# Expert and attention weight loads re-timed around the first token scatter, with the high/low weight splits redistributed over ScalarE, VectorE and GpSimd

A Trainium2 kernel in raw Bass, reviewed for correctness before it was run.

## The reference

~~~python
import numpy as np
import jax
import jax.numpy as jnp
def _softmax(x, axis=-1):
    return jax.nn.softmax(x, axis=axis)
def _gelu(x):
    return jax.nn.gelu(x, approximate=True)
def _silu(x):
    return jax.nn.silu(x)
def _sigmoid(x):
    return jax.nn.sigmoid(x)
def _layernorm(x, axis=-1, eps=1e-05):
    m = jnp.mean(x, axis=axis, keepdims=True)
    v = jnp.var(x, axis=axis, keepdims=True)
    return (x - m) / jnp.sqrt(v + eps)
def _scatter_add(tgt, idx, src, axis=0):
    return tgt.at[idx].add(src)
def _segment_sum(src, seg, n):
    return jax.ops.segment_sum(src, seg, n)
kernel_name = 'mk_macaron_d1_jaxref_r8_33ad34'
def setup_inputs(seed: int=0):
    np.random.seed(seed)
    _w = jnp.asarray
    def _L0_attn_setup():
        import jax, jax.numpy as jnp
        import numpy as np
        D_MODEL = 256
        NUM_HEADS = 16
        HEAD_DIM = D_MODEL // NUM_HEADS
        SCALE = HEAD_DIM ** (-0.5)
        ALPHA = 1.0
        key = jax.random.key(seed)
        ks = jax.random.split(key, 9)
        B, T = (2, 256)
        s = 0.02
        w = lambda k: jax.random.normal(k, (D_MODEL, D_MODEL), jnp.float32) * s
        b = lambda k: jax.random.normal(k, (D_MODEL,), jnp.float32) * s
        return {'x': jax.random.normal(ks[0], (B, T, D_MODEL), jnp.float32), 'q_w': w(ks[1]), 'q_b': b(ks[2]), 'k_w': w(ks[3]), 'k_b': b(ks[4]), 'v_w': w(ks[5]), 'v_b': b(ks[6]), 'o_w': w(ks[7]), 'o_b': b(ks[8])}
    _L0_attn_in = _L0_attn_setup()
    def _L0_ffn_setup():
        import jax, jax.numpy as jnp
        import numpy as np
        TOPK = 2
        NORM_TOPK = True
        SCALE = 1.0
        EPS = 1e-09
        key = jax.random.key(seed)
        ks = jax.random.split(key, 9)
        h, i, E = (256, 128, 16)
        std = 0.02
        return {'x': jax.random.normal(ks[0], (1, 256, h), jnp.float32), 'Wr': jax.random.normal(ks[1], (E, h), jnp.float32) * std, 'bias': jnp.zeros((E,), jnp.float32), 'Wg': jax.random.normal(ks[2], (E, h, i), jnp.float32) * std, 'Wu': jax.random.normal(ks[3], (E, h, i), jnp.float32) * std, 'Wd': jax.random.normal(ks[4], (E, i, h), jnp.float32) * std, 'sWg': jax.random.normal(ks[5], (h, i), jnp.float32) * std, 'sWu': jax.random.normal(ks[6], (h, i), jnp.float32) * std, 'sWd': jax.random.normal(ks[7], (i, h), jnp.float32) * std}
    _L0_ffn_in = _L0_ffn_setup()
    _d = {'L0_attn_x': _L0_attn_in['x'], 'L0_attn_q_w': _L0_attn_in['q_w'], 'L0_attn_q_b': _L0_attn_in['q_b'], 'L0_attn_k_w': _L0_attn_in['k_w'], 'L0_attn_k_b': _L0_attn_in['k_b'], 'L0_attn_v_w': _L0_attn_in['v_w'], 'L0_attn_v_b': _L0_attn_in['v_b'], 'L0_attn_o_w': _L0_attn_in['o_w'], 'L0_attn_o_b': _L0_attn_in['o_b'], 'L0_ffn_Wr': _L0_ffn_in['Wr'], 'L0_ffn_bias': _L0_ffn_in['bias'], 'L0_ffn_Wg': _L0_ffn_in['Wg'], 'L0_ffn_Wu': _L0_ffn_in['Wu'], 'L0_ffn_Wd': _L0_ffn_in['Wd'], 'L0_ffn_sWg': _L0_ffn_in['sWg'], 'L0_ffn_sWu': _L0_ffn_in['sWu'], 'L0_ffn_sWd': _L0_ffn_in['sWd']}
    _x0 = _d['L0_attn_x']
    _d['L0_attn_x'] = jax.random.normal(jax.random.fold_in(jax.random.key(seed), 1), (2, 512, 256), dtype=_x0.dtype)
    del _x0
    return _d
def reference(L0_attn_x, L0_attn_q_w, L0_attn_q_b, L0_attn_k_w, L0_attn_k_b, L0_attn_v_w, L0_attn_v_b, L0_attn_o_w, L0_attn_o_b, L0_ffn_Wr, L0_ffn_bias, L0_ffn_Wg, L0_ffn_Wu, L0_ffn_Wd, L0_ffn_sWg, L0_ffn_sWu, L0_ffn_sWd):
    def _L0_attn_ref(x, q_w, q_b, k_w, k_b, v_w, v_b, o_w, o_b):
        import jax, jax.numpy as jnp
        import numpy as np
        D_MODEL = 256
        NUM_HEADS = 16
        HEAD_DIM = D_MODEL // NUM_HEADS
        SCALE = HEAD_DIM ** (-0.5)
        ALPHA = 1.0
        B, T, D = x.shape
        H, HD = (NUM_HEADS, HEAD_DIM)
        def proj_split(w, bias):
            y = x @ w.T + bias
            return y.reshape(B, T, H, HD).transpose(0, 2, 1, 3).reshape(B * H, T, HD)
        Q = proj_split(q_w, q_b)
        K = proj_split(k_w, k_b)
        V = proj_split(v_w, v_b)
        S = jnp.einsum('hid,hjd->hij', K, Q) * SCALE
        idx = jnp.arange(T)
        delta = idx[:, None] - idx[None, :]
        decay = jnp.where(delta < 0, 0.0, -delta.astype(jnp.float32) ** ALPHA)
        S = jnp.where(delta < 0, -jnp.inf, S) + decay
        C = jax.nn.softmax(S, axis=-1)
        attn = jnp.einsum('hij,hjd->hid', C, V)
        attn = attn.reshape(B, H, T, HD).transpose(0, 2, 1, 3).reshape(B, T, D)
        return attn @ o_w.T + o_b
    def _L0_ffn_ref(x, Wr, bias, Wg, Wu, Wd, sWg, sWu, sWd):
        import jax, jax.numpy as jnp
        import numpy as np
        TOPK = 2
        NORM_TOPK = True
        SCALE = 1.0
        EPS = 1e-09
        b, s, h = x.shape
        E = Wr.shape[0]
        xt = x.reshape(b * s, h)
        logits = xt @ Wr.T + bias
        probs = jax.nn.softmax(logits, axis=-1)
        topk_val, topk_idx = jax.lax.top_k(probs, TOPK)
        if NORM_TOPK:
            w = topk_val / (jnp.sum(topk_val, axis=-1, keepdims=True) + EPS)
        else:
            w = topk_val
        w = w * SCALE
        g = jnp.einsum('th,ehi->tei', xt, Wg)
        u = jnp.einsum('th,ehi->tei', xt, Wu)
        y = jnp.einsum('tei,eih->teh', jax.nn.silu(g) * u, Wd)
        oh = jax.nn.one_hot(topk_idx, E, dtype=x.dtype)
        routed = jnp.einsum('tke,tk,teh->th', oh, w, y)
        shared = jax.nn.silu(xt @ sWg) * (xt @ sWu) @ sWd
        return (routed + shared).reshape(b, s, h)
    x = L0_attn_x
    x = x + 0.5 * _L0_ffn_ref(_layernorm(x, axis=-1), L0_ffn_Wr, L0_ffn_bias, L0_ffn_Wg, L0_ffn_Wu, L0_ffn_Wd, L0_ffn_sWg, L0_ffn_sWu, L0_ffn_sWd)
    x = x + _L0_attn_ref(_layernorm(x, axis=-1), L0_attn_q_w, L0_attn_q_b, L0_attn_k_w, L0_attn_k_b, L0_attn_v_w, L0_attn_v_b, L0_attn_o_w, L0_attn_o_b)
    x = x + 0.5 * _L0_ffn_ref(_layernorm(x, axis=-1), L0_ffn_Wr, L0_ffn_bias, L0_ffn_Wg, L0_ffn_Wu, L0_ffn_Wd, L0_ffn_sWg, L0_ffn_sWu, L0_ffn_sWd)
    return x
_drawn_inputs = setup_inputs
def setup_inputs(seed=0):
    import zlib
    import numpy as np
    out = dict(_drawn_inputs(seed))
    spreads = {'L0_ffn_bias': (0.0, 0.8)}
    factors = {'L0_attn_q_w': 8.0,
     'L0_attn_q_b': 64.0,
     'L0_attn_k_w': 8.0,
     'L0_attn_k_b': 22.548,
     'L0_attn_v_b': 8.0,
     'L0_attn_o_b': 2.954,
     'L0_ffn_Wr': 7.39,
     'L0_ffn_Wg': 6.784,
     'L0_ffn_Wu': 6.694,
     'L0_ffn_Wd': 6.69,
     'L0_ffn_sWg': 4.845,
     'L0_ffn_sWu': 4.753,
     'L0_ffn_sWd': 4.769}
    for name, (base, spread) in spreads.items():
        noise = np.random.default_rng([zlib.crc32(name.encode()), seed]).standard_normal(out[name].shape)
        drawn = base * np.exp(spread * noise) if base else spread * noise
        out[name] = jnp.asarray(drawn.astype(out[name].dtype))
    for name, factor in factors.items():
        out[name] = (out[name] * factor).astype(out[name].dtype)
    return out
~~~

## The kernel before

This version passed the check below.

Parts that the change does not touch are left out, as marked.

~~~python
from contextlib import ExitStack
import concourse.bass as bass
from concourse import mybir
ALU = mybir.AluOpType
ACT = mybir.ActivationFunctionType
AX = mybir.AxisListType
F32 = mybir.dt.float32
F32R = mybir.dt.float32r
BF16 = mybir.dt.bfloat16
F16 = mybir.dt.float16
I32 = mybir.dt.int32
U32 = mybir.dt.uint32
P = 128
NEG = -3.0e38
def macaron_kernel(nc, x, q_w, k_w, v_w, o_w, qk_b, v_b, o_b, r_w, r_b, experts, masks, out):
    B, SEQ, D = x.shape
    E = experts.shape[0] - 1
    F = experts.shape[2] // 6
    N = B * SEQ
    NT = N // P
    KT = D // P
    NP_ = NT // 2
    H, HD = 16, 16
    QT = SEQ // P
    NB = (2 * N + E * (P - 1)) // P
    G = 4
    NG = B * H // G
    RING = 4
    PEEL = 5
    EPS_LN, EPS_TOP = 1e-5, 1e-9
    WE = KT * 2 * F + D
    GU = 2 * F
    XW = D + 1
    NOWHERE = 1 << 29
    STK = 6 * HD
    STM = STK + 2
    STD = STM + 3
    VW = HD + 1
# ... lines 39 to 41 left out
    slots_x = nc.dram_tensor("slots_x", (NB * P, XW), F32, kind="Internal").ap()
    results = nc.dram_tensor("results", (2 * 2 * N, D), F32, kind="Internal").ap()
    parts_d = nc.dram_tensor("parts_d", (2, KT, B, 3, P, SEQ), BF16, kind="Internal").ap()
    with ExitStack() as ctx:
        def sb(name, shape, dt=F32, to=ctx):
            return to.enter_context(nc.sbuf_tensor(name, shape, dt))
        def sem(name):
            return ctx.enter_context(nc.semaphore(name))
        bank = [ctx.enter_context(nc.psum_tensor(f"bank{i}", [P, 512], F32)) for i in range(8)]
# ... lines 51 to 70 left out
        eps = sb("eps", [P, 1])
        dec = sb("dec", [P, SEQ + 1])
        dec_b = dec[:, SEQ:SEQ + 1]
        dec_d = sb("dec_d", [P, P], BF16)
        rows_k = sb("rows_k", [3, SEQ], BF16)
# ... lines 76 to 100 left out
        r0 = ExitStack()
        wa_raw = [sb(f"wa_raw{j}", [P, KT, D], F32, r0) for j in "qkv"]
        r0.close()
        wa_l = [sb(f"wa{j}_l", [P, KT, D], F32R, r1) for j in "qkv"]
# ... lines 105 to 162 left out
        V = sb("V", [P, NT, H * VW + 16])
        s_x = [sem(f"s_x{r}") for r in range(NP_)]
        s_small = sem("s_small")
        s_const = sem("s_const")
# ... lines 167 to 182 left out
        s_lt = sem("s_lt")
        s_lr = sem("s_lr")
        s_lg = sem("s_lg")
        s_ex = sem("s_ex")
        s_oh = sem("s_oh")
        s_cnt = sem("s_cnt")
        s_rk = sem("s_rk")
        s_slot = sem("s_slot")
        s_bex = sem("s_bex")
        s_sc = [sem(f"s_sc{i}") for i in range(4)]
        s_to = sem("s_to")
        s_xb = [sem(f"s_xb{i}") for i in range(RING)]
        s_xt = sem("s_xt")
        s_xth = sem("s_xth")
        s_xtl = sem("s_xtl")
        s_gu = sem("s_gu")
        s_sg = sem("s_sg")
        s_hm = sem("s_hm")
        s_ht = sem("s_ht")
        s_hth = sem("s_hth")
        s_htl = sem("s_htl")
        s_y = sem("s_y")
        s_ysh = sem("s_ysh")
        s_ye = sem("s_ye")
        s_yi = sem("s_yi")
        s_ys = [sem(f"s_ys{i}") for i in range(RING)]
        s_yg = [sem(f"s_yg{i}") for i in range(NT)]
        s_cm0 = sem("s_cm0")
        s_cmb = sem("s_cmb")
        s_was = [sem(f"s_was{i}") for i in range(3)]
        s_wah = sem("s_wah")
        s_wap = sem("s_wap")
        s_qkb = sem("s_qkb")
        s_vone = sem("s_vone")
        s_msk = sem("s_msk")
        s_row = sem("s_row")
        s_dec = sem("s_dec")
        s_resb = sem("s_resb")
        s_qk = sem("s_qk")
        s_ph = sem("s_ph")
        s_pr = sem("s_pr")
        s_pm = sem("s_pm")
        s_pl = sem("s_pl")
        s_pd = [sem(f"s_pd{i}") for i in range(8)]
        s_vp = sem("s_vp")
        s_v = sem("s_v")
        s_stk = [sem(f"s_stk{i}") for i in range(3)]
        s_s = sem("s_s")
        s_max = sem("s_max")
        s_nm = sem("s_nm")
        s_mt = sem("s_mt")
        s_mts = sem("s_mts")
        s_mr = [sem(f"s_mr{i}") for i in range(2)]
        s_st = sem("s_st")
        s_exp = sem("s_exp")
        s_pv = sem("s_pv")
        s_ot = sem("s_ot")
        s_otr = sem("s_otr")
        s_att = sem("s_att")
        s_wos = sem("s_wos")
        s_wo = sem("s_wo")
        s_o = sem("s_o")
        s_res2 = sem("s_res2")
        s_out = sem("s_out")
        order = [E] + list(range(E))
        POOL_LOWS = range(2, 11)
        VEC_LOWS = [q for q in range(E + 1) if q not in POOL_LOWS]
        NJ = NT + NB
        behind = {0: (3, 0), 2: (3, 384), 1: (4, 0)}
        off = [512, 1024, 896]
        LEAD = 6
        s_bank = [0, 1, 5]
        o_bank = [(5, 1), (2, 3)]
        NH = B * H
        NS_CONST = 19
        def three(eng, to, xs, ws, ins):
            terms = [(k, a, b) for k in range(KT) for a, b in ((0, 0), (0, 1), (1, 0))] if ins is None else ins
            for i, (k, a, b) in enumerate(terms):
                mm = eng.matmul(to, xs(k, a), ws(k, b), start=i == 0, stop=i == len(terms) - 1)
            return mm
        turns = [(n, r) for n in (0, 1) for r in range(NT // 2)]
        turns += [(2, 0), (2, 1), (3, 0), (3, 1), (2, 2), (2, 3), (3, 2), (3, 3)]
        def number(n, r):
            return turns.index((n, r)) + 1
        def turn_bank(n, r):
            return bank[r % 2 + (2 if n == 3 and r < 2 else 0)]
        def turned(n, r, i):
            to, at = (xo, 2 * P * r) if n == 2 and r < 2 else (xnT, 2 * P * r)
            return to[i][:, :, at:at + 2 * P]
        def back(q, r, k):
            return q + (r - k) // RING, (r - k) % RING
        def over_blocks(step):
            for b in range(NB + 3):
                step(b, [0 <= b - k < NB for k in range(4)])
        block = ctx.enter_context(nc.Block())
        @block.sync
        def _(sp):
            def load_x(r):
                sp.dma_start(res[:, 2 * r:2 * r + 2, :], x_v[:, 2 * r:2 * r + 2, :]).then_inc(s_x[r], 16)
            def load_expert(q):
                sp.dma_start(w_raw[:, order[q], :], experts[order[q]]).then_inc(s_w[q], 16)
            for r in range(NP_):
                load_x(r)
            sp.dma_start(rw_s[:], r_w).then_inc(s_small, 16)
            sp.dma_start(rb[:], r_b.partition_broadcast(P)).then_inc(s_small, 16)
            sp.dma_start(qkb[:], qk_b).then_inc(s_small, 16)
            sp.dma_start(vb[:], v_b.partition_broadcast(P)).then_inc(s_small, 16)
            sp.dma_start(ob[:], o_b.partition_broadcast(P)).then_inc(s_small, 16)
            at = SEQ + 1
            sp.dma_start(masks_s[:, 0:P], masks[:, at:at + P]).then_inc(s_msk, 16)
            sp.dma_start(masks_s[0:3, P:P + SEQ], masks[0:3, at + P:at + P + SEQ]).then_inc(s_msk, 16)
            sp.dma_start(masks_s[32:37, P:P + SEQ], masks[3:8, at + P:at + P + SEQ]).then_inc(s_msk, 16)
            for q in range(3):
                load_expert(q)
            sp.dma_start(dec[:], masks[:, 0:at]).then_inc(s_msk, 16)
            for q in range(3, 11):
                load_expert(q)
            sp.wait_ge(s_zero, 3)
            sp.dma_start(slots_x.rearrange("(p a) d -> p a d", p=P),
                         zeros[:, None, :].to_broadcast([P, NB, XW])).then_inc(s_fill, 16)
            for q in range(11, E + 1):
                load_expert(q)
            for j, w in enumerate((q_w, k_w, v_w)):
                sp.dma_start(wa_raw[j][:], w).then_inc(s_was[j], 16)
            def blocks(f):
                def load(q, r):
                    sp.dma_start(xb[r][:], slots_x[bass.ds((q * RING + r) * P, P), :]).then_inc(s_xb[r], 16)
                def step(q, r):
                    sp.wait_ge(s_xt, q * RING + (r + f * NB + 1))
                    sp.wait_ge(s_yi, q * RING + (r + f * NB + 1))
                    load(q + 1, r)
                for i in range(4):
                    sp.wait_ge(s_sc[i], 16 * NT // 2 * (f + 1))
                for b in range(RING):
                    load(0, b)
                with sp.Fori(0, NB // RING - 1) as n:
                    for r in range(RING):
                        step(n, r)
                for r in range(NB % RING):
                    step(NB // RING - 1, r)
            def load_results(f):
                for r in range(RING):
                    sp.wait_ge(s_ys[r], 16 * ((NB - r + RING - 1) // RING) * (f + 1))
                rows_v = results.rearrange("(f k t p) d -> f t p k d", f=2, k=2, p=P)
                for t in range(NT):
                    sp.dma_start(yg[t][:], rows_v[f, t]).then_inc(s_yg[t], 16)
            def attention():
                def store_parts(it):
                    sp.wait_ge(s_pl, it + 1)
                    c, m, op = it // 4, it // 2 % 2, it % 2
                    sp.dma_start(parts_d[op, m, c].rearrange("i p t -> p i t"), part[it % 5][:])\
                        .then_inc(s_pd[it], 16)
                def load_stacks(g):
                    c, hg = g // 4, g % 4
                    for it in (4 * c + hg // 2 * 2, 4 * c + hg // 2 * 2 + 1):
                        sp.wait_ge(s_pd[it], 16)
                    if g == 0:
                        sp.wait_ge(s_cmb, NT)
                    if g >= 3:
                        sp.wait_ge(s_st, 3 * G * (g - 2))
                    for op, stk in ((1, stk_k), (0, stk_q)):
                        row = 0
                        for a, n in ((0, 3), (1, 2), (2, 1)):
                            src = parts_d[op, hg // 2, c].rearrange("i (d h) t -> d i h t", d=HD)
                            src = src[:, :, hg % 2 * G:(hg % 2 + 1) * G, :].rearrange("d i h t -> d i (h t)")
                            src = src[:, a:a + 1, :].to_broadcast([HD, n, G * SEQ]) if op else src[:, 0:n, :]
                            dst = stk[g % 3][row:row + n * HD, :, :].rearrange("p h t -> p (h t)")
                            sp.dma_start(dst, src).then_inc(s_stk[g % 3], 16)
                            row += n * HD
                def decay_rows(i):
                    for to, own in ((stk_k[i][STM:STD, :, :], rows_k), (stk_q[i][STK:STD, :, :], rows_q)):
                        n = own.shape[0]
                        sp.dma_start(to, own[:, None, :].to_broadcast([n, G, SEQ])).then_inc(s_dec, 16)
                def store_maxima(g):
                    sp.wait_ge(s_mts, g + 1)
                    dst = stk_k[g % 3][STK:STM, :, :].rearrange("a u (i t) -> a (u i) t", t=P)
                    sp.dma_start(dst, mT[g % 2][:]).then_inc(s_mr[g % 2], 16)
                for it in (0, 1):
                    store_parts(it)
                load_stacks(0)
                for it in (2, 3, 4):
                    store_parts(it)
                load_stacks(1)
                sp.wait_ge(s_row, 3)
                for i in range(3):
                    decay_rows(i)
                for it in (5, 6, 7):
                    store_parts(it)
                load_stacks(2)
# ... lines 372 to 387 left out
        def _(pool):
# ... lines 389 to 418 left out
            def scatter(f):
                for k in range(2):
                    for half in range(2):
                        tiles = range(half * NT // 2, (half + 1) * NT // 2)
                        if k:
                            pool.wait_ge(s_sc[half], 16 * len(tiles) * (f + 1))
                        elif half == 0:
                            pool.wait_ge(s_xn, NP_ * (2 * f + 1))
                        pool.tensor_copy(xn[:, tiles[0]:tiles[-1] + 1, D].bitcast(I32),
                                         to_row[:, 2 * f + k, tiles[0]:tiles[-1] + 1]).then_inc(s_to, 1)
                        pool.wait_ge(s_to, 4 * f + 2 * k + half + 1)
                        pool.wait_ge(s_slot, 2 * f + k + 1)
                        if f == 0 and k == 0 and half == 0:
                            pool.wait_ge(s_fill, 16)
                        for t in tiles:
                            where = bass.IndirectOffsetOnAxis(ap=slot[:, k, t:t + 1], axis=0)
                            pool.indirect_dma_start(slots_x, where, xn[:, t, :], None)\
                                .then_inc(s_sc[2 * k + half], 16)
            def scatter_results(f):
                def step(b, live):
# ... lines 439 to 442 left out
                        c = b - 3
                        pool.wait_ge(s_ye, f * NB + c + 1)
                        pool.wait_ge(s_yi, f * NB + c + 1)
                        where = bass.IndirectOffsetOnAxis(ap=yi[c % (2 * RING)][:], axis=0)
                        pool.indirect_dma_start(results, where, ysb[c % RING][:], None, bounds_check=4 * N - 1,
                                                oob_is_err=False).then_inc(s_ys[c % RING], 16)
                over_blocks(step)
            pool.memset(V[:], 1.0).then_inc(s_vone, 1)
            pool.wait_ge(s_small, 80)
            pool.tensor_scalar(qkb[:, 0, :], qkb[:, 0, :], HD ** -0.5, None, ALU.mult).then_inc(s_qkb, 1)
            for q in POOL_LOWS:
                split_low(q)
            scatter(0)
            scatter_results(0)
            for it in range(8):
                pool.wait_ge(s_pm, it + 1)
                pool.tensor_tensor(part[it % 5][:, 2, :], pq[it % 2][:], part[it % 5][:, 1, :], ALU.subtract)\
                    .then_inc(s_pl, 1)
            for t in range(NT):
                pool.tensor_tensor(res[:, t, :], res[:, t, :], ob[:], ALU.add).then_inc(s_resb, 1)
            for it in range(3, 8):
                pool.wait_ge(s_pd[it], 16)
            raw = wo_raw[:]
            pool.dma_start(raw, o_w).then_inc(s_wos, 16)
            pool.wait_ge(s_wos, 16)
            link(pool.tensor_copy(wo[0][:], raw))
            pool.tensor_tensor(wo[1][:], raw, wo[0][:].bitcast(F32), ALU.subtract).then_inc(s_wo, 1)
            scatter(1)
            scatter_results(1)
        @block.scalar
        def _(act):
            loads = [0]
            def load_table(func):
                act.activation(warm[:, loads[0]:loads[0] + 1], eps[:], func)
                loads[0] += 1
            def split_high(q):
                act.wait_ge(s_w[q], 16)
                act.activation(wh[:, order[q], :], w_raw[:, order[q], :], ACT.Copy).then_inc(s_whi, 1)
            def deviation(n, r):
                act.wait_ge(s_mv, NP_ * n + r + 1)
                act.activation(dev[:, 2 * r:2 * r + 2], mv[:, 2 * r:2 * r + 2, 1], ACT.Sqrt, bias=eps[:])\
                    .then_inc(s_dev, 1)
            def turn_high(n, r):
                act.wait_ge(s_tr, number(n, r))
                src = turn_bank(n, r)[:].rearrange("p (k t) -> p k t", k=KT)
                act.activation(turned(n, r, 0), src, ACT.Copy).then_inc(s_thi, 1)
            def hidden(j, par, first):
                act.wait_ge(s_gu, j + 1)
                if not first:
                    act.wait_ge(s_hm, j - 1)
                act.activation(sg[par][:], bank[2 + par][:, 0:F], ACT.Silu).then_inc(s_sg, 1)
            def hidden_high(j, par, first):
                act.wait_ge(s_ht, j + 1)
                if not first:
                    act.wait_ge(s_y, j - 1)
                act.activation(hT[par][0][:], bank[4 + par][:, 0:P], ACT.Copy).then_inc(s_hth, 1)
            def logits_out(f, i):
                act.wait_ge(s_rt, 2 * f + i + 1)
                act.activation(lgT[:, i * 512:(i + 1) * 512], bank[4 + i][0:E, :], ACT.Copy).then_inc(s_lt, 1)
            def ffn(f):
                load_table(ACT.Exp)
                act.wait_ge(s_lg, f + 1)
                act.activation(pr[:], lg[:], ACT.Exp).then_inc(s_ex, 1)
                load_table(ACT.Silu)
                if f == 0:
                    for q in range(NP_ + 2, E + 1):
                        split_high(q)
                for i in range(NT + 2):
                    if i < NT:
                        hidden(f * NJ + i, (f * NJ + i) % 2, i < 2 and not f)
                    if 0 <= i - 1 < NT:
                        hidden_high(f * NJ + i - 1, (f * NJ + i - 1) % 2, i - 1 < 2 and not f)
                if f == 0:
                    act.wait_ge(s_msk, 64)
                    act.activation(dec_d[:], masks_s[:, 0:P], ACT.Copy).then_inc(s_row, 1)
                    act.activation(rows_k[:], masks_s[0:3, P:P + SEQ], ACT.Copy).then_inc(s_row, 1)
                    act.activation(rows_q[:], masks_s[32:37, P:P + SEQ], ACT.Copy).then_inc(s_row, 1)
                    for j in range(3):
                        act.wait_ge(s_was[j], 16)
                        act.activation(wa[j][0][:], wa_raw[j][:], ACT.Copy, scale=1.0 if j else HD ** -0.5)\
                            .then_inc(s_wah, 1)
                def step(b, live):
                    j = f * NJ + NT + b
                    if live[0]:
                        act.wait_ge(s_xt, f * NB + b + 1)
                        if b < 2:
                            act.wait_ge(s_gu, j - 1)
                        act.activation(xT[b % 2][0][:], bank[b % 2][:, 0:D].rearrange("p (k t) -> p k t", k=KT),
                                       ACT.Copy).then_inc(s_xth, 1)
                    if live[1]:
                        hidden(j - 1, (j - 1) % 2, False)
                    if live[2]:
                        hidden_high(j - 2, j % 2, False)
                over_blocks(step)
            act.wait_ge(s_zero, 2)
            load_table(ACT.Sqrt)
            for r in range(NP_ + 2):
                if r < NP_:
                    deviation(0, r)
                if r == 2:
                    act.wait_ge(s_small, 80)
                    act.activation(rw[0][:], rw_s[:], ACT.Copy).then_inc(s_rw, 1)
                if r >= 2:
                    turn_high(0, r - 2)
                    split_high(r - 2)
            for q in (NP_, NP_ + 1):
                split_high(q)
            for i in range(2):
                logits_out(0, i)
            ffn(0)
            def part_high(it):
                m, op = it // 2 % 2, it % 2
                act.wait_ge(s_qk, it + 1)
                if it >= 5:
                    act.wait_ge(s_pd[it - 5], 16)
                act.activation(part[it % 5][:, 0, :], bank[2 + it % 2][:], ACT.Identity, bias=qkb[:, op, m:m + 1])\
                    .then_inc(s_ph, 1)
            load_table(ACT.Sqrt)
            act.wait_ge(s_qkb, 1)
            for r in range(3):
                deviation(1, r)
                if r < 2:
                    turn_high(1, r)
            def part_middle(it):
                act.wait_ge(s_pr, it + 1)
                act.activation(part[it % 5][:, 1, :], pq[it % 2][:], ACT.Copy).then_inc(s_pm, 1)
            part_high(0)
            for it in (1, 2):
                part_high(it)
                part_middle(it - 1)
            deviation(1, 3)
            part_high(3)
            part_middle(2)
            for r in (2, 3):
                turn_high(1, r)
            part_middle(3)
            part_high(4)
            for it in range(5, 8):
                part_high(it)
                part_middle(it - 1)
            part_middle(7)
            load_table(ACT.Exp)
            def out_of_v(g):
                act.wait_ge(s_pv, g + 1)
                if g >= 2:
                    act.wait_ge(s_otr, g - 1)
                if g == 0:
                    for it in range(3, 8):
                        act.wait_ge(s_pd[it], 16)
                act.activation(osb[g % 2][:], bank[6][:], ACT.Copy).then_inc(s_ot, 1)
            act.wait_ge(s_msk, 64)
            for n in range(NH):
                for i, (a, b) in enumerate(((0, 512), (512, 1024), (1024, 1280))):
                    act.wait_ge(s_st, 3 * n + i + 1)
                    if n >= 6 and i == 0:
                        act.wait_ge(s_pv, (n - 6) // G + 1)
                    act.activation(ct[n % 6][:, a:b], bank[2 + i][:, 0:b - a], ACT.Exp, bias=dec_b if i else 0.0)\
                        .then_inc(s_exp, 1)
                if n % G == 2 and n > G:
                    out_of_v(n // G - 1)
                if n - (NH - LEAD) in (0, 1):
                    turn_high(2, n - (NH - LEAD))
            load_table(ACT.Sqrt)
            for r in range(2):
                deviation(2, r)
            out_of_v(NG - 1)
            for turn in turns[10:14]:
                turn_high(*turn)
            logits_out(1, 0)
            for r in (2, 3):
                deviation(2, r)
            for r in (2, 3):
                turn_high(3, r)
            logits_out(1, 1)
            ffn(1)
        @block.tensor
        def _(pe):
            def turn(n, r):
                if r >= 2 and n < 2:
                    pe.wait_ge(s_tlo, number(n, r - 2))
                for k in range(KT):
# ... lines 624 to 654 left out
            def ffn(f):
# ... lines 656 to 671 left out
                for i in range(NT + 2):
                    j = f * NJ + i
                    if i < NT:
                        gate_up(j, j % 2, f == 0 and i < 2, rows(i), w_s)
                    if 0 <= i - 1 < NT:
                        hidden_turn(j - 1, (j - 1) % 2, f == 0 and i - 1 < 2)
                    if 0 <= i - 2 < NT:
                        if i - 2 >= 2:
# ... lines 680 to 682 left out
                if f == 0:
                    pe.wait_ge(s_wlo_v, len(VEC_LOWS))
                    pe.wait_ge(s_wlo_p, len(POOL_LOWS))
                whl = [w[:].rearrange("p e n -> p (e n)") for w in (wh, wl)]
                at = {}
                pe.wait_ge(s_bex, f + 1)
                def step(b, live):
                    j, n = f * NJ + NT + b, f * NB + b
                    if b % RING == 0 and b < NB:
                        regs = [pe.alloc_register(f"expert{f}_{i}") for i in range(b, min(b + RING, NB))]
                        pe.load(regs, bexi[0:1, b:b + len(regs)])
                        for i, reg in enumerate(regs):
                            at[b + i] = pe.snap(reg, donate=True, min_val=0, max_val=(E - 1) * WE)
                    if live[0]:
                        pe.wait_ge(s_xb[b % RING], 16 * (f * ((NB - b % RING + RING - 1) // RING) + b // RING + 1))
                        if b < 2 and f:
                            pe.wait_ge(s_xtl, n - 1)
                        for k in range(KT):
# ... lines 701 to 703 left out
                    if live[1]:
                        pe.wait_ge(s_xtl, n)
                        gate_up(j - 1, (j - 1) % 2, b - 1 >= 2, lambda k, a: xT[(b - 1) % 2][a][:, k, :],
                                lambda k, c: whl[c][:, bass.ds(at[b - 1] + k * GU, GU)])
                    if live[2]:
                        hidden_turn(j - 2, j % 2, b - 2 >= 2)
                    if live[3]:
                        if f or b >= 5:
                            pe.wait_ge(s_ye, n - 4)
                        down(j - 3, (j - 3) % 2, lambda c: whl[c][:, bass.ds(at[b - 3] + KT * GU, D)])
                over_blocks(step)
            pe.wait_ge(s_const, 1)
            for r in range(NP_):
                pe.wait_ge(s_xn, r + 1)
                turn(0, r)
            pe.wait_ge(s_rw, 2)
            pe.wait_ge(s_const, 2)
            for r in range(NP_):
                logits(0, r)
            for i in range(2):
# ... lines 724 to 737 left out
            def score(n, i):
                g, u, num = n // G, n % G, QT * n + QT - 1 - i
                if n % G == 0 and i == QT - 1:
                    pe.wait_ge(s_stk[g % 3], 96 * (g // 3 + 1))
                if num >= 3:
# ... lines 743 to 745 left out
            def scores_t(n, i):
                g, u = n // G, n % G
                if n % G == 0 and i == 0:
                    pe.wait_ge(s_mr[g % 2], 16 * (g // 2 + 1))
                if n >= 1:
# ... lines 751 to 759 left out
                else:
                    for j, (b, at) in behind.items():
                        if b == 2 + i:
                            mm = pe.matmul(bank[b][:, at:at + SEQ - (j + 1) * P], q[:, u, j * P:(j + 1) * P],
                                           k[:, u, (j + 1) * P:SEQ], start=True, stop=True)
                mm.then_inc(s_st, 1)
# ... lines 766 to 771 left out
            def times_v(g, j, behind_it):
                c, hg = g // 4, g % 4
                if (j, behind_it) == (0, False):
                    pe.wait_ge(s_exp, 3 * G * (g + 1))
                    if g >= 1:
                        pe.wait_ge(s_ot, g)
                lo, hi, at = ((j + 1) * P, SEQ, off[j]) if behind_it else (j * P, (j + 1) * P, j * P)
                for u in range(G):
                    n, h = G * g + u, G * hg + u
                    mm = pe.matmul(bank[6][32 * u:32 * u + 32, lo:hi], V[:, c * QT + j, h * VW:h * VW + 32],
                                   ct[n % 6][:, at:at + hi - lo], start=j == 0, stop=not behind_it,
                                   skip_group_check=True)
                if j == QT - 1:
# ... lines 785 to 795 left out
            for r in range(2):
                pe.wait_ge(s_xn, NP_ + r + 1)
                turn(1, r)
            pe.wait_ge(s_wap, 3)
            pe.wait_ge(s_tlo, NP_ + 2)
            for it in range(4):
                qk_product(it)
            for r in (2, 3):
                pe.wait_ge(s_xn, NP_ + r + 1)
                turn(1, r)
            v_products(range(QT))
            pe.wait_ge(s_tlo, 2 * NP_)
            for it in (4, 5):
                qk_product(it)
# ... lines 810 to 825 left out
            for n in range(G - LEAD, NH + G):
# ... lines 827 to 829 left out
                for i in range(QT):
                    if 0 <= ahead < NH:
                        score(ahead, QT - 1 - i)
                    if 0 <= n < NH and i:
                        scores_t(n, i - 1)
                    if i == 1 and ahead % G == 0 and G <= ahead <= NH:
                        maxima_turn(ahead // G - 1)
                    if n >= G:
                        for j, behind_it in v_steps.get((n % G, i), ()):
                            times_v(n // G - 1, j, behind_it)
                if n == NH + 3:
                    pe.wait_ge(s_xn, 2 * NP_ + 1)
                    turn(3, 0)
                if n % G == 3 and n > G:
                    out_turn(n // G - 1)
                if n == NH - LEAD:
# ... lines 846 to 849 left out
                if n == NH - LEAD + 2:
                    pe.wait_ge(s_tlo, 2 * NP_ + 2)
                    pe.wait_ge(s_wo, 1)
                    project(0)
                    project(1)
                if n == NH - LEAD + 4:
                    project(2)
                    project(3)
            pe.wait_ge(s_xn, 2 * NP_ + 2)
            turn(3, 1)
            for r in (2, 3):
# ... lines 861 to 870 left out
            for r in (2, 3):
                pe.wait_ge(s_xn, 2 * NP_ + r + 1)
                turn(3, r)
            for r in (2, 3):
# ... lines 875 to 878 left out
        def _(dve):
# ... lines 880 to 897 left out
            def normal_rows(n, r):
                dve.wait_ge(s_dev, NP_ * n + r + 1)
                link(dve.reciprocal(rstd[:, 2 * r:2 * r + 2], dev[:, 2 * r:2 * r + 2]))
                for t in (2 * r, 2 * r + 1):
# ... lines 902 to 976 left out
            def ffn(f):
                route(f)
                for i in range(NT + 3):
                    j = f * NJ + i
                    if i < NT:
                        times_up(j, j % 2, f == 0 and i < 2)
                    if 0 <= i - 1 < NT:
                        hidden_low(j - 1, (j - 1) % 2)
                    if 0 <= i - 3 < NT:
                        dve.wait_ge(s_y, j - 2)
                        dve.scalar_tensor_tensor(out=res[:, i - 3, :], in0=bank[6 + (j - 3) % 2][:, 0:D], scalar=0.5,
                                                 in1=res[:, i - 3, :], op0=ALU.mult, op1=ALU.add).then_inc(s_ysh, 1)
                    if f == 0 and i + 2 < len(VEC_LOWS):
                        split_low(i + 2)
                if f == 0:
                    for j in range(3):
                        dve.wait_ge(s_wah, j + 1)
                        dve.scalar_tensor_tensor(out=wa[j][1][:], in0=wa_raw[j][:], scalar=1.0 if j else HD ** -0.5,
                                                 in1=wa[j][0][:].bitcast(F32), op0=ALU.mult, op1=ALU.subtract)\
                            .then_inc(s_wap, 1)
# ... lines 997 to 1026 left out
            def router_low():
                dve.wait_ge(s_small, 80)
                dve.wait_ge(s_rw, 1)
                dve.tensor_tensor(rw[1][:], rw_s[:], rw[0][:].bitcast(F32), ALU.subtract).then_inc(s_rw, 1)
            for r in range(NP_ + 2):
                if r < NP_:
                    loaded(r)
                    statistics(r)
                if 1 <= r <= NP_:
                    normal_rows(0, r - 1)
                if r == NP_:
                    router_low()
                if r >= 2:
# ... lines 1040 to 1051 left out
            def v_rows(tiles):
                for t in tiles:
                    dve.wait_ge(s_vp, t + 1)
                    to = V[:, t, 0:H * VW].rearrange("p (h w) -> p h w", w=VW)[:, :, 0:HD]
                    dve.tensor_tensor(to, bank[4 + t % 2 * 2][:, 0:D].rearrange("p (h w) -> p h w", w=HD),
                                      vb[:].rearrange("p (h w) -> p h w", w=HD), ALU.add).then_inc(s_v, 1)
            combine(0, 0)
# ... lines 1059 to 1083 left out
            def maximum(n, i):
# ... lines 1085 to 1087 left out
                s_i = bank[s_bank[num % 3]][:, 0:w]
                dve.tensor_tensor_reduce(s_i, s_i, dec[:, SEQ - w:SEQ], 1.0, NEG,
                                         ALU.add, ALU.max, mmax[g % 2][:, n % G * QT + i:n % G * QT + i + 1])\
                    .then_inc(s_max, 1)
# ... lines 1092 to 1099 left out
            def normalise(g):
# ... lines 1101 to 1106 left out
                link(dve.reciprocal(rc[:], src[:, :, :, HD]))
                to = att[:, c * QT:(c + 1) * QT, hg * G * HD:(hg + 1) * G * HD].rearrange("p i (u w) -> p i u w", w=HD)
                dve.tensor_tensor(to, src[:, :, :, 0:HD], rc[:].unsqueeze(3).to_broadcast([P, QT, G, HD]), ALU.mult)\
                    .then_inc(s_att, 1)
            def maxima_out(n):
                if n % G == 0 and G <= n <= NH:
                    g = n // G - 1
                    dve.wait_ge(s_mt, g + 1)
                    if g >= 2:
                        dve.wait_ge(s_mr[g % 2], 16 * (g // 2))
                    dve.tensor_copy(mT[g % 2][:], bank[7][:].bitcast(BF16)[0:2 * G * QT, 0:P]).then_inc(s_mts, 1)
            dve.wait_ge(s_msk, 64)
            part_rest(4)
            part_rest(5)
# ... lines 1121 to 1136 left out
            for n in range(G - LEAD, NH + G + 1):
# ... lines 1138 to 1143 left out
                else:
                    maxima_out(ahead)
                if ahead % G == G - 1 and ahead < NH:
                    negated(ahead // G)
                if n == NH + G:
                    for r in range(2):
                        normal_rows(2, r)
                if n % G == 0 and n >= 2 * G:
                    normalise(n // G - 2)
                if n == NH - LEAD + 1:
# ... lines 1154 to 1167 left out
            ffn(1)
            for r in range(NP_):
                combine(1, r)
_INS = ["x", "q_w", "k_w", "v_w", "o_w", "qk_b", "v_b", "o_b", "r_w", "r_b", "experts", "masks"]
# ... lines 1172 to 1188 left out
def kernel(**inputs):
# ... lines 1190 to 1194 left out
    for i in "qkvo":
        given[f"{i}_w"] = _by_partition(a[f"attn_{i}_w"].T)
    given["q_w"], given["k_w"] = (_heads_inside(given[f"{i}_w"]) for i in "qk")
    given["r_w"] = _by_partition(a["ffn_Wr"].T)
    given["qk_b"] = np.stack([_heads_inside(a[f"attn_{i}_b"]).reshape(-1, P) for i in "qk"]).transpose(2, 0, 1)
# ... lines 1200 to 1203 left out
    given["experts"] = np.concatenate([gu, d], axis=2)
    given["masks"] = _masks()
    nc = bacc.Bacc("TRN2", target_bir_lowering=False, num_devices=1)
    arrays, args = {}, []
    for name in _INS:
        arrays[f"in_{name}"] = v = np.ascontiguousarray(given[name])
        args.append(nc.dram_tensor(f"in_{name}", v.shape, mybir.dt.from_np(v.dtype), kind="ExternalInput").ap())
    args.append(nc.dram_tensor("out", given["x"].shape, F32, kind="ExternalOutput").ap())
# ... lines 1212 to 1215 left out
~~~

## The change

The change keeps weight traffic out of the way of the first dispatch of token rows. Eight experts load early and three more load behind the zero fill. The last six experts and the q, k and v weights are then released one at a time as the scatter DMAs of the first feed-forward layer complete, with the decay table last. The high-part splits of experts 8 to 16 move into the shared-expert loop on ScalarE. GpSimd keeps fewer low-part splits, so it reaches the scatter sooner, and VectorE takes the rest.

~~~diff
--- before.py
+++ after.py
@@ -244,9 +244,10 @@
         s_o = sem("s_o")
         s_res2 = sem("s_res2")
         s_out = sem("s_out")
         order = [E] + list(range(E))
-        POOL_LOWS = range(2, 11)
+        EARLY = 8
+        POOL_LOWS = range(2, EARLY)
         VEC_LOWS = [q for q in range(E + 1) if q not in POOL_LOWS]
         NJ = NT + NB
         behind = {0: (3, 0), 2: (3, 384), 1: (4, 0)}
         off = [512, 1024, 896]
@@ -291,20 +292,24 @@
             at = SEQ + 1
             sp.dma_start(masks_s[:, 0:P], masks[:, at:at + P]).then_inc(s_msk, 16)
             sp.dma_start(masks_s[0:3, P:P + SEQ], masks[0:3, at + P:at + P + SEQ]).then_inc(s_msk, 16)
             sp.dma_start(masks_s[32:37, P:P + SEQ], masks[3:8, at + P:at + P + SEQ]).then_inc(s_msk, 16)
-            for q in range(3):
-                load_expert(q)
-            sp.dma_start(dec[:], masks[:, 0:at]).then_inc(s_msk, 16)
-            for q in range(3, 11):
+            for q in range(EARLY):
                 load_expert(q)
             sp.wait_ge(s_zero, 3)
             sp.dma_start(slots_x.rearrange("(p a) d -> p a d", p=P),
                          zeros[:, None, :].to_broadcast([P, NB, XW])).then_inc(s_fill, 16)
-            for q in range(11, E + 1):
+            for q in range(EARLY, EARLY + 3):
                 load_expert(q)
-            for j, w in enumerate((q_w, k_w, v_w)):
-                sp.dma_start(wa_raw[j][:], w).then_inc(s_was[j], 16)
+            late = E + 1 - (EARLY + 3)
+            for j in range(late):
+                sp.wait_ge(s_sc[j // (NT // 2)], 16 * (j % (NT // 2) + 1))
+                load_expert(EARLY + 3 + j)
+            for j, (to, w) in enumerate(zip(wa_raw, (q_w, k_w, v_w))):
+                i = late + j
+                sp.wait_ge(s_sc[i // (NT // 2)], 16 * (i % (NT // 2) + 1))
+                sp.dma_start(to[:], w).then_inc(s_was[j], 16)
+            sp.dma_start(dec[:], masks[:, 0:at]).then_inc(s_msk, 16)
             def blocks(f):
                 def load(q, r):
                     sp.dma_start(xb[r][:], slots_x[bass.ds((q * RING + r) * P, P), :]).then_inc(s_xb[r], 16)
                 def step(q, r):
@@ -504,15 +509,17 @@
                 act.wait_ge(s_lg, f + 1)
                 act.activation(pr[:], lg[:], ACT.Exp).then_inc(s_ex, 1)
                 load_table(ACT.Silu)
                 if f == 0:
-                    for q in range(NP_ + 2, E + 1):
+                    for q in range(NP_ + 3, EARLY):
                         split_high(q)
                 for i in range(NT + 2):
                     if i < NT:
                         hidden(f * NJ + i, (f * NJ + i) % 2, i < 2 and not f)
                     if 0 <= i - 1 < NT:
                         hidden_high(f * NJ + i - 1, (f * NJ + i - 1) % 2, i - 1 < 2 and not f)
+                    if f == 0 and EARLY + i <= E:
+                        split_high(EARLY + i)
                 if f == 0:
                     act.wait_ge(s_msk, 64)
                     act.activation(dec_d[:], masks_s[:, 0:P], ACT.Copy).then_inc(s_row, 1)
                     act.activation(rows_k[:], masks_s[0:3, P:P + SEQ], ACT.Copy).then_inc(s_row, 1)
@@ -546,10 +553,11 @@
                     turn_high(0, r - 2)
                     split_high(r - 2)
             for q in (NP_, NP_ + 1):
                 split_high(q)
-            for i in range(2):
-                logits_out(0, i)
+            logits_out(0, 0)
+            split_high(NP_ + 2)
+            logits_out(0, 1)
             ffn(0)
             def part_high(it):
                 m, op = it // 2 % 2, it % 2
                 act.wait_ge(s_qk, it + 1)
~~~

## The check

The check is the build for the chip, then a run in the instruction-level simulator with its race detector on. The run must end, and the outputs must be finite and agree with the reference within bounds. The ways it can end:

A. it passes
B. a data race: two accesses to the same memory (SBUF, PSUM or DRAM) that nothing orders, a PSUM bank conflict among them
C. a semaphore race: a wait that different increments can meet, or an increment or clear that is not ordered with a wait and can change what the wait sees
D. deadlock or hang: instructions wait on each other for ever, whether the build finds the cycle, the simulator stops, or the run times out
E. NaN or inf turns up in an output or on the way
F. wrong values: finite, but they differ from the reference by more than the check allows
G. a read of memory that was never written or still holds another tile's data, or an access out of bounds
H. the build refuses the kernel: no space, an operand or instruction that the hardware rules do not allow, or a check of the builder such as low-precision accumulation
I. the chip stops the program with an error

## The review, before the run

Sizes: N=1024, NT=8, NP_=4, E=16, NB=31, EARLY=8, `late`=6.

**New waits on `s_sc` (least trusted).** For `f`=0, SP now waits for `s_sc[0]` at 16, 32, 48 and 64, and for `s_sc[1]` at 16 and 32, before experts 11 to 16. It then waits for `s_sc[1]` at 48 and 64 and `s_sc[2]` at 16 before q, k and v.

The incrementer is `scatter(0)`. For each (k, half) it runs `for t in tiles:` and issues four `indirect_dma_start` calls, each `.then_inc(s_sc[2 * k + half], 16)`, with no wait between them. Up to four DMAs on one semaphore are therefore in flight when SP asks for 16. That value can come from the first scatter, or from a mix of several scatters' per-engine completions. The same holds at 32 and 48; only 64 names a definite set.

The Trainium skill's DMA page says that when DMAs in flight share a semaphore, an intermediate multiple of 16 does not show which of them landed. It also says that DMAs on one queue are not ordered in completion. The waits only pace the loads, so no data depends on which scatter finished. The wait is still ambiguous to a detector that tracks semaphores.

The earlier code avoids this form wherever it is visible:
- `s_small` is waited on only at 80, and `s_msk` only at 64.
- `s_stk` is waited on in whole groups of 96.
- `s_sc` was waited on only at 64·(f+1).
- `s_x`, `s_w`, `s_was` and `s_pd` have one semaphore per transfer, `s_yg` has one per tile, and GpSimd's result scatters use the ring `s_ys`.

The one escape is a detector that treats one GpSimd queue as completing in order. The separate `s_ys` and `s_sc` semaphores suggest that it does not.

**Counts of the high splits.** ScalarE does 0–3 in the start loop, then 4 and 5, then 6 between the two `logits_out` calls. `range(NP_ + 3, EARLY)` gives 7, and `EARLY + i <= E` with i=0..8 gives 8–16. That is all 17, in order, so a count-based `s_whi` wait keeps its meaning.

**Counts of the low splits.** `POOL_LOWS` is 2–7, six entries. `VEC_LOWS` is 0, 1, 8–16, eleven entries. VectorE's `i + 2 < len(VEC_LOWS)` runs i=0..8 inside `range(NT + 3)`=11 trips. TensorE's waits use `len(...)`, so they follow.

**Deadlock.** Expert 11 needs a scatter. The scatter needs GpSimd's low splits through 7, `s_slot` and `s_fill`. Split 7 needs `s_w[7]`, which has no scatter wait, and ScalarE reaches it before its shared loop. `route(f)` stands before VectorE's loop, so `s_slot` should not depend on late splits. In that loop the high split in ScalarE's trip i itself waits only for `s_w[8+i]`, and VectorE's split 8+i follows ScalarE's same trip. `s_sc[2]` ≥ 16 needs only GpSimd's k=1 pass. No cycle was found.

**`dec` moved to the end.** `s_msk` still totals 64, and the visible readers wait for 64. ScalarE's wait comes after its shared loop, and the load stands behind SP's scatter gates, the last of them `s_sc[2]` ≥ 16, so it ends.

**Buffers.** `wa_raw` is loaded later than before, and its readers still wait for `s_was[j]` and `s_wah`. The low splits of experts 8–10 change engine. TensorE waits on both low semaphores before the routed blocks, which also covers the `wh` writes. A reuse of `w_raw` memory could hide in the omitted allocation lines, but nothing visible suggests one.

**Shapes, dtypes, numerics.** The same DMAs and arithmetic are issued, with no new tile or operand form. `zip(wa_raw, (q_w, k_w, v_w))` keeps the pairing. The zero fill still waits for `s_zero` and is waited on through `s_fill`.

Chances: A 25%, B 4%, C 63%, D 4%, E 0.5%, F 1.5%, G 1%, H 0.5%, I 0.5%.
Forecast: C

## The result

The version failed with a semaphore race.

~~~text
SemaphoreRace: SP (I-78) waits for semaphore $147 s_sc0 >= 16, which can be met by Pool (I-461) (incremented it to 16) and also by Pool (I-470) (incremented it to 64): on hardware the wait may pass after either.
~~~

## The repair

A later version passed the same check. Against the failing version:

~~~diff
--- before.py
+++ after.py
@@ -294,26 +294,27 @@
             sp.dma_start(masks_s[0:3, P:P + SEQ], masks[0:3, at + P:at + P + SEQ]).then_inc(s_msk, 16)
             sp.dma_start(masks_s[32:37, P:P + SEQ], masks[3:8, at + P:at + P + SEQ]).then_inc(s_msk, 16)
             for q in range(EARLY):
                 load_expert(q)
             sp.wait_ge(s_zero, 3)
             sp.dma_start(slots_x.rearrange("(p a) d -> p a d", p=P),
                          zeros[:, None, :].to_broadcast([P, NB, XW])).then_inc(s_fill, 16)
             for q in range(EARLY, EARLY + 3):
                 load_expert(q)
-            late = E + 1 - (EARLY + 3)
-            for j in range(late):
-                sp.wait_ge(s_sc[j // (NT // 2)], 16 * (j % (NT // 2) + 1))
-                load_expert(EARLY + 3 + j)
-            for j, (to, w) in enumerate(zip(wa_raw, (q_w, k_w, v_w))):
-                i = late + j
-                sp.wait_ge(s_sc[i // (NT // 2)], 16 * (i % (NT // 2) + 1))
-                sp.dma_start(to[:], w).then_inc(s_was[j], 16)
+            for q, (gate_sem, count) in zip(range(EARLY + 3, E + 1, 2), ((s_to, 2), (s_sc[0], 8 * NT), (s_to, 3))):
+                sp.wait_ge(gate_sem, count)
+                load_expert(q)
+                load_expert(q + 1)
+            sp.wait_ge(s_sc[1], 8 * NT)
+            for j, w in enumerate((q_w, k_w)):
+                sp.dma_start(wa_raw[j][:], w).then_inc(s_was[j], 16)
+            sp.wait_ge(s_to, 4)
+            sp.dma_start(wa_raw[2][:], v_w).then_inc(s_was[2], 16)
             sp.dma_start(dec[:], masks[:, 0:at]).then_inc(s_msk, 16)
             def blocks(f):
                 def load(q, r):
                     sp.dma_start(xb[r][:], slots_x[bass.ds((q * RING + r) * P, P), :]).then_inc(s_xb[r], 16)
                 def step(q, r):
                     sp.wait_ge(s_xt, q * RING + (r + f * NB + 1))
                     sp.wait_ge(s_yi, q * RING + (r + f * NB + 1))
                     load(q + 1, r)
                 for i in range(4):
~~~

## Why

**The fault.** The cause is the pair of new SP waits on partial values of the scatter semaphores: `sp.wait_ge(s_sc[j // (NT // 2)], 16 * (j % (NT // 2) + 1))` before experts 11 to 16, and the same form with `i = late + j` before q, k and v. With NT=8, `late` is 6. The first wait, at j=0, is `s_sc[0]` ≥ 16, which is the semaphore and value in the message. The later values are 32, 48 and 64 on `s_sc[0]`, then 16, 32, 48 and 64 on `s_sc[1]`, then 16 on `s_sc[2]`.

The producer is `scatter(0)`. For k=0 and half=0, GpSimd runs `for t in tiles:` over four tiles. It issues four `indirect_dma_start` calls, each with `.then_inc(s_sc[2 * k + half], 16)`, and no wait stands between them. All four can be in flight at once. Four increments of 16 take `s_sc[0]` from 0 to 64.

In the reported run one scatter, Pool (I-461), took it to 16 and another, Pool (I-470), took it to 64. No wait makes the first of these finish before the second is issued. Per-engine completions of several scatters could then add up to 16 and satisfy the wait before the first has finished. The wait therefore has more than one possible source, and the tool refuses it. Only 64 is definite in this feed-forward layer, because it needs all four.

**The repair.** These lines remove every partial value:

- `zip(range(EARLY + 3, E + 1, 2), ((s_to, 2), (s_sc[0], 8 * NT), (s_to, 3)))` releases experts 11 to 16 in pairs.
- `sp.wait_ge(s_sc[1], 8 * NT)` releases q and k.
- `sp.wait_ge(s_to, 4)` releases v.

`8 * NT` is 64, the full sum of four scatters. `s_to` is raised by 1 by GpSimd's `tensor_copy`, and GpSimd itself waits with `pool.wait_ge(s_to, 4 * f + 2 * k + half + 1)` before it goes on. So only one copy can bring `s_to` to 2, to 3 or to 4.

The gates still follow the scatter's progress. The copy that makes `s_to` 2 comes after the first four scatters are issued, but not necessarily landed. The copies that make it 3 and 4 come after GpSimd's own waits for `s_sc[0]` ≥ 64 and `s_sc[1]` ≥ 64.

This cures the ambiguity and does not merely hide it: each remaining gate is met by one event or by a complete set. The price is coarser pacing, with experts and q/k released in pairs.

Writing the q, k and v loads as a loop over two and a separate `v_w` line only makes room for the different gates. `EARLY`, the new `POOL_LOWS`, the moved ScalarE splits and the late `dec` load stay as they were in the failing version, so none of them caused this failure.

**Not settled.** The message covers only the first wait. That the waits at 32 and 48, and the partial ones on `s_sc[1]` and `s_sc[2]`, would be refused in turn follows from the same code, but is not run. Why the tool named the increment to 64 rather than one of those between is not shown. No timing is shown, so whether the pacing helps is open.

## On a chip

The wait could pass on a chip on a mixture of the four scatters' partial completions, since the DMA page of the Trainium skill says DMAs in flight that share a semaphore can fill each other's count. Here that should only shift when a weight load starts: the earlier version issued the same loads with no scatter wait at all and passed, so no data appears to hang on these gates. This rests on that page and the code; nothing was run on a chip.

## The review in hindsight

The review was right. The deciding step was to go from the new waits to their incrementer and count: four `indirect_dma_start` calls on one `s_sc` semaphore "with no wait between them", against waits at 16, 32 and 48, so that "only 64 names a definite set". The first wait it listed, `s_sc[0]` at 16, is the one the tool reported.

It also kept two questions apart. It found that "no data depends on which scatter finished" and still held the wait to be ambiguous. The comparison with the other semaphores, which are waited on at full totals or kept one per transfer, supported the forecast. It left open the escape of a detector that treats the GpSimd queue as completing in order; the run closed that. No real flaw shows in the argument.

## What to carry to other kernels

When a change adds a wait on an existing DMA semaphore, find every DMA that increments it and ask how many can be in flight together. If several can and no wait stands between them, only a value that takes in all of them names a definite event, even when they are issued from one queue. A wait used only to pace other work is held to the same rule as one that guards data. For a finer gate, use a semaphore per transfer or, for pacing alone, a compute instruction's counter whose increments are ordered one after another; such a counter does not by itself show that a DMA has landed.
